# A change to a kernel

A Trainium2 kernel in raw Bass. Each change is traced through the code before it is run; then its result is given, and at the end why.

## The inputs

The reference program's inputs, by name, type and shape:

~~~text
x: float32 [8, 256, 512]
ctx_2048: float32 [8, 256, 512]
L0_xattn_Wq: float32 [512, 512]
L0_xattn_Wk: float32 [128, 512]
L0_xattn_Wv: float32 [128, 512]
L0_xattn_Wfc: float32 [512, 512]
L0_xattn_bfc: float32 [512]
L0_ffn_gate_weight: float32 [8, 512]
L0_ffn_gate_w: float32 [8, 352, 512]
L0_ffn_up_w: float32 [8, 352, 512]
L0_ffn_down_w: float32 [8, 512, 352]
L0_ffn_sh_gate_w: float32 [704, 512]
L0_ffn_sh_up_w: float32 [704, 512]
L0_ffn_sh_down_w: float32 [512, 704]
~~~

## The kernel

This version passes the check below. Parts that the changes do not touch are left out, as marked.

~~~python
from contextlib import ExitStack
import concourse.bass as bass
from concourse import mybir
F32 = mybir.dt.float32
BF16 = mybir.dt.bfloat16
I32 = mybir.dt.int32
ALU = mybir.AluOpType
ACT = mybir.ActivationFunctionType
AX = mybir.AxisListType
P = 128
D = 512
KD = D // P
BATCH, SEQ = 8, 256
T = BATCH * SEQ
TILES = T // P
HEADS, GROUPS, HD = 32, 8, 16
HPG = HEADS // GROUPS
SCALE = HD ** -0.5
EPS = 1e-5
NE, F = 8, 352
SH = 2
FT = [(0, 128), (128, 128), (256, 96)]
GU_W = KD * 2 * F
DN_W = len(FT) * D
SLOTS = 2 * T // P + NE - 1
BLOCKS, BT = 4, 512
TPB = BT // P
KQ = 1 + KD
# ... lines 29 to 32 left out
UH = HEADS // 2
UG = UH // HPG
UNITS = 2 * BATCH
FILLS = 4
VW = 32
FREE = 16
EARLY = TILES // 2
PA, PB, PC = SH * EARLY, SLOTS, SH * (TILES - EARLY)
def build(nc, x, ctxT, wqT, wkvT, wfcT, bfc, gwT, wgu, wdn, wdt, out):
# ... lines 42 to 45 left out
    v_dram = dram("v_dram", (TILES, P, GROUPS * VW))
    v_blocks = v_dram.rearrange("(n a) p c -> n p a c", a=TPB)
    neg_max = dram("neg_max", (UNITS, 3, 2 * UH, P), BF16)
# ... lines 49 to 56 left out
    out_tiles = out.rearrange("(t p) d -> t p d", p=P)
    slot_x_tiles = slot_x.rearrange("(t p) d -> t p d", p=P)
    slot_y_tiles = slot_y.rearrange("(t p) d -> t p d", p=P)
    with ExitStack() as ctx:
        def sb(name, shape, dt=F32):
            return ctx.enter_context(nc.sbuf_tensor("sb_" + name, shape, dt))
        def sem(name):
            return ctx.enter_context(nc.semaphore(name))
        bank = [ctx.enter_context(nc.psum_tensor(f"bank{i}", [P, 512], F32)) for i in range(8)]
        weights = sb("weights", [P, (NE + SH) * (GU_W + DN_W)])
        GU0, DN0 = 0, NE * GU_W
        SHGU0 = NE * (GU_W + DN_W)
        SHDN0 = SHGU0 + SH * GU_W
        def words(at, n):
            return weights[:, at:at + n]
        q_words, k_words, v_words, p_words = UH * SEQ // 2, UG * SEQ // 2, 2 * UG * VW, 2 * HPG * SEQ
        at = 0
        q_st = [words(at + s * q_words, q_words).bitcast(BF16).rearrange("p (h t) -> p h t", h=UH) for s in range(4)]
        at += 4 * q_words
        k_st = [words(at + s * k_words, k_words).bitcast(BF16).rearrange("p (g t) -> p g t", g=UG) for s in range(4)]
        at += 4 * k_words
        v_st = [words(at + s * v_words, v_words).rearrange("p (k g c) -> p k g c", k=2, g=UG) for s in range(4)]
        at += 4 * v_words
# ... lines 80 to 94 stand in the diff
        at += KD * 2 * P
        parts = [words(at + s * 768, 768).bitcast(BF16).rearrange("p (s t) -> p s t", s=3) for s in range(2)]
        at += 2 * 768
        rest = [words(at + s * BT, BT) for s in range(2)]
        at += 2 * BT
# ... lines 100 to 105 stand in the diff
        at += KD * D
        a_in = [words(at + s * D, D) for s in range(2)]
        at += 2 * D
        oT = [words(at + s * D, D).rearrange("p (k t) -> p k t", k=KD) for s in range(2)]
        at += 2 * D
        bfc_sb = words(at, D)
        at += D
        assert at == SHGU0
        assert P3_0 >= NE * GU_W
        rows = sb("rows", [P, 8 * D])
        def row(i):
            return rows[:, i * D:(i + 1) * D]
        ident = sb("ident", [P, P])
        tri = sb("tri", [P, P])
        ones = sb("ones", [P, P])
        lower = sb("lower", [P, NE, NE])
        iota_f = sb("iota_f", [P, SLOTS + 1])
        gw_sb = sb("gw_sb", [P, KD, NE])
        zero_row = sb("zero_row", [P, D])
        stats = sb("stats", [P, TPB, 6])
        mv = sb("mv", [P, TPB, 2])
        var_e = sb("var_e", [P, TPB])
        std = sb("std", [P, TPB])
        rs_a = sb("rs_a", [P, TPB])
        rs_b = sb("rs_b", [P, TPB])
        rstd = sb("rstd", [P, TPB])
        attn_u = [row(i).rearrange("p (q n) -> p q n", q=2) for i in range(2)]
        o_raw = [rows[:, 2 * D + s * SEQ:2 * D + (s + 1) * SEQ] for s in range(2)]
        mx = [rows[:, 3 * D + s * 2 * UH:3 * D + (s + 1) * 2 * UH].rearrange("p (h q) -> p h q", h=UH) for s in range(2)]
        o_rec = rows[:, 3 * D + 4 * UH:3 * D + 4 * UH + 2 * HPG].rearrange("p (q h) -> p q h", q=2)
# ... lines 136 to 141 stand in the diff
        cmp_a = rows[:, 4 * D:6 * D]
        cmp_b = rows[:, 6 * D:8 * D]
        h_sb = [sb(f"h{i}", [P, F]) for i in range(2)]
        sil = [sb(f"sil{i}", [P, F]) for i in range(2)]
        hT = [sb(f"hT{i}", [P, len(FT), P]) for i in range(2)]
        logits = sb("logits", [P, TILES, NE])
        score = sb("score", [P, TILES, NE])
        wsel = sb("wsel", [P, TILES, NE])
        sel = sb("sel", [P, TILES, NE])
        pos = sb("pos", [P, TILES, NE])
        run_a = sb("run_a", [P, TILES, NE])
        run_b = sb("run_b", [P, TILES, NE])
        t_tile = sb("t_tile", [P, 4, TILES])
        gmax = sb("gmax", [P, TILES, NE // 2])
        grank = sb("grank", [P, TILES, NE // 2])
        cnt = sb("cnt", [P, 6, NE])
        slot_e = sb("slot_e", [P, 2, SLOTS + 1])
        run_c = sb("run_c", [P, TILES])
        tile_cmp = sb("tile_cmp", [P, (SLOTS + 1) * NE])
        w1 = sb("w1", [P, TILES])
        w2 = sb("w2", [P, TILES])
        p1_i = sb("p1_i", [P, TILES], I32)
        p2_i = sb("p2_i", [P, TILES], I32)
        gu_off = sb("gu_off", [P, SLOTS + 1], I32)
        dn_off = sb("dn_off", [P, SLOTS + 1], I32)
        w_kv, w_q, w_fc, w_gate = sem("w_kv"), sem("w_q"), sem("w_fc"), sem("w_gate")
        w_shared, w_routed = sem("w_shared"), sem("w_routed")
        consts = sem("consts")
        zeroed = sem("zeroed")
        step = sem("step")
        pstep = sem("pstep")
        pool_passed, dve_passed = sem("pool_passed"), sem("dve_passed")
        x_ld = [sem(f"x_ld{s}") for s in range(2)]
        c_ld = [sem(f"c_ld{s}") for s in range(2)]
        var_done, std_done, ln_done = sem("var_done"), sem("std_done"), sem("ln_done")
        xT_ready, xT_free = sem("xT_ready"), sem("xT_free")
        kq_ready, v_ready, v_free = sem("kq_ready"), sem("v_ready"), sem("v_free")
        part1, rest_done, part3 = sem("part1"), sem("rest_done"), sem("part3")
        parts_st = [sem(f"parts_st{s}") for s in range(2)]
        v_st_dma = [sem(f"v_st_dma{s}") for s in range(2)]
# ... lines 182 to 188 stand in the diff
        st_ready, exp_done, pv_ready, pv_evac = sem("st_ready"), sem("exp_done"), sem("pv_ready"), sem("pv_evac")
        attn_done = sem("attn_done")
        attn_st = [sem(f"attn_st{s}") for s in range(2)]
        a_ld = [sem(f"a_ld{s}") for s in range(2)]
        r_ld = [sem(f"r_ld{s}") for s in range(2)]
        ota_ready, ota_evac, fc_ready, xb_done = sem("ota_ready"), sem("ota_evac"), sem("fc_ready"), sem("xb_done")
        x2_done, var2_done, std2_done, ln2_done = sem("x2_done"), sem("var2_done"), sem("std2_done"), sem("ln2_done")
        lnt_ready, lnt_evac, gate_ready, gate_evac = sem("lnt_ready"), sem("lnt_evac"), sem("gate_ready"), sem("gate_evac")
        x2_stored = [sem(f"x2_stored{s}") for s in range(2)]
        xn2_stored = [sem(f"xn2_stored{s}") for s in range(2)]
        lnt_stored = [sem(f"lnt_stored{s}") for s in range(2)]
        soft_in, soft_exp, sel_done, pre_ready, slots_done, offs_done = (
            sem("soft_in"), sem("soft_exp"), sem("sel_done"), sem("pre_ready"), sem("slots_done"), sem("offs_done"))
        sc_ld = [sem(f"sc_ld{s}") for s in range(2)]
        sc_st = [sem(f"sc_st{s}") for s in range(2)]
        sx_ld = [sem(f"sx_ld{s}") for s in range(2)]
        x2_ld = [sem(f"x2_ld{s}") for s in range(2)]
        base_st = [sem(f"base_st{s}") for s in range(2)]
        g_ready, u_ready, sil_done, h_done = sem("g_ready"), sem("u_ready"), sem("sil_done"), sem("h_done")
        ht_ready, ht_evac, dn_done, y_evac = sem("ht_ready"), sem("ht_evac"), sem("dn_done"), sem("y_evac")
        slot_ld = [sem(f"slot_ld{s}") for s in range(2)]
        xt_ready, xt_evac = sem("xt_ready"), sem("xt_evac")
# ... lines 211 to 216 left out
        YB0, YC0 = EARLY, EARLY + SLOTS
        GU_BANKS = [(0, 1), (2, 3)]
        Y_BANKS = [4, 5]
        HT_BANK, XT_BANK = 6, 7
        block = ctx.enter_context(nc.Block())
        @block.sync
        def _(sp):
            def load_block(n):
                s = n % 2
                if n >= 2:
                    sp.wait_ge(v_ready, n - 1)
                sp.dma_start(cxT[s], ctxT[n]).then_inc(c_ld[s], 16)
                if n >= 2:
                    sp.wait_ge(xT_ready, TPB * (n - 1))
                sp.dma_start(x_in[s], x_blocks[n]).then_inc(x_ld[s], 16)
            sp.dma_start(wkv_sb, wkvT).then_inc(w_kv, 16)
            load_block(0)
            sp.dma_start(wq_sb, wqT).then_inc(w_q, 16)
            load_block(1)
            def store_parts(n, l):
                sp.wait_ge(part3, KQ * n + l + 1)
                dst = k_parts if l == 0 else q_parts[:, (l - 1) * P:l * P]
# ... lines 239 to 253 stand in the diff
                        q_st[s][HD * i:HD * (i + 1)],
                        q_parts[PARTS_Q[i], half * UH * HD:(half + 1) * UH * HD, bass.ds(b * SEQ, SEQ)]
                        .rearrange("(h d) t -> d h t", d=HD)).then_inc(st_ld[s], 16)
                    sp.dma_start(
                        k_st[s][HD * i:HD * (i + 1)],
                        k_parts[PARTS_K[i], half * UG * HD:(half + 1) * UG * HD, bass.ds(b * SEQ, SEQ)]
                        .rearrange("(g d) t -> d g t", d=HD)).then_inc(st_ld[s], 16)
                for kt in range(2):
# ... lines 262 to 267 stand in the diff
                             neg_max[bass.ds(v, 1)].rearrange("o s r c -> (o s) (r c)")).then_inc(nm_in[s], 16)
            def store_attn(u, b, half, n):
# ... lines 270 to 282 stand in the diff
                sp.dma_start(words(dn, 2 * D), wdn[e]).then_inc(w_shared, 16)
                sp.dma_start(words(dn + 2 * D, D)[0:FT[2][1]], wdt[e]).then_inc(w_shared, 16)
            with sp.Fori(0, 3) as i:
                sp.dma_start(slot_x_tiles[bass.ds(i * (SLOTS // 3), SLOTS // 3)].rearrange("t p d -> p t d"),
                             zero_row[:].unsqueeze(1).broadcast_to([P, SLOTS // 3, D])).then_inc(zeroed, 16)
                for r in range(4):
                    u = i * 4 + (1 + r)
# ... lines 290 to 300 stand in the diff
                sp.dma_start(a_in[s], attn_dram[bass.ds(b, 1), s].rearrange("o p d -> (o p) d")).then_inc(a_ld[s], 16)
            def load_res_rows(b, s):
                sp.dma_start(res_in[s], x_tiles[bass.ds(b * 2 + s, 1)].rearrange("o p d -> (o p) d")).then_inc(r_ld[s], 16)
            def load_gate_up(e, s):
                half = GU_W // 2
                sp.dma_start(weights[:, bass.ds(e * GU_W + (GU0 + s * half), half)],
                             wgu[bass.ds(e, 1), :, s * half:(s + 1) * half].rearrange("o p n -> (o p) n")
                             ).then_inc(w_routed, 16)
            def tile_of(dram_tiles, t):
                return dram_tiles[bass.ds(t, 1)].rearrange("o p d -> (o p) d")
            def store_lnT(t, s):
                sp.wait_ge(lnt_evac, t + 1)
                sp.dma_start(tile_of(xnT_dram, t), lnT[s]).then_inc(lnt_stored[s], 16)
            def store_x2(t, s):
                sp.wait_ge(x2_done, t + 1)
                sp.dma_start(tile_of(x2_dram, t), x2_sb[s]).then_inc(x2_stored[s], 16)
            def store_xn2(t, s):
                sp.wait_ge(ln2_done, t + 1)
                sp.dma_start(tile_of(xn2_dram, t), xn2_sb[s]).then_inc(xn2_stored[s], 16)
            for s in range(2):
                load_attn(0, s)
                load_res_rows(0, s)
# ... lines 323 to 353 left out
            for s in range(2):
                sp.wait_ge(lnt_stored[s], FREE + 16 * TILES // 2)
                sp.wait_ge(x2_stored[s], FREE + 16 * TILES // 2)
                sp.wait_ge(xn2_stored[s], FREE + 16 * TILES // 2)
# ... lines 358 to 370 left out
            def load_down(e):
                dn = DN0 + e * DN_W
# ... lines 373 to 433 left out
        def _(pool):
# ... lines 435 to 454 left out
            def cut(n, i, s, l):
                par = (KQ * s + l) % 2
                pool.wait_ge(rest_done, KQ * n + (KQ + l + 1))
                pool.sem_inc(pool_passed, 1)
                nc.gpsimd.tensor_copy(parts[par][:, 1, :], rest[par]).then_inc(pstep, 1)
                pool.wait_ge(pstep, KQ * n + (7 + l + 1))
                nc.gpsimd.tensor_tensor(parts[par][:, 2, :], rest[par], parts[par][:, 1, :],
                                        ALU.subtract).then_inc(part3, 1)
            with pool.Fori(0, BLOCKS // 2) as i:
                for s in range(2):
                    for l in range(KQ):
                        cut(i * 2 + s, i, s, l)
            pool.wait_ge(part3, KQ * BLOCKS)
            for s in range(4):
                nc.gpsimd.memset(k_st[s][STACK:ROWS], 1.0).then_inc(kones, 1)
            pstep0 = 7 + KQ * BLOCKS
            def cut_max(v, par):
                pool.wait_ge(nm_rest_done, v + 1)
                pool.sem_inc(pool_passed, 1)
                nc.gpsimd.tensor_copy(nm[par][:, 1, :], nm_rest[par]).then_inc(pstep, 1)
                pool.wait_ge(pstep, v + (pstep0 + 1))
                nc.gpsimd.tensor_tensor(nm[par][:, 2, :], nm_rest[par], nm[par][:, 1, :],
                                        ALU.subtract).then_inc(nm_done, 1)
                pool.wait_ge(nm_done, v + 1)
                pool.sem_inc(pool_passed, 1)
                nc.gpsimd.dma_start(neg_max[bass.ds(v, 1)].rearrange("o s r c -> r (o s) c"),
                                    nm[par]).then_inc(nm_out[par], 16)
            with pool.Fori(0, UNITS // 2) as i:
# ... lines 483 to 498 left out
            for s in range(2):
                pool.wait_ge(y_st[s], FREE + 16 * ((SLOTS + 1 - s) // 2))
# ... lines 501 to 510 left out
        def _(act):
            for stored in parts_st + v_st_dma + lnt_stored:
                act.sem_inc(stored, FREE)
            act.wait_ge(consts, 2)
            def cut_first(n, i, s, l):
                par, uses = (KQ * s + l) % 2, (KQ * s + l) // 2
                act.wait_ge(kq_ready, KQ * n + (l + 1))
                act.wait_ge(parts_st[par], i * (16 * KQ) + (FREE + 16 * uses))
                nc.scalar.copy(parts[par][:, 0, :], bank[l][:]).then_inc(part1, 1)
            with act.Fori(0, BLOCKS // 2) as i:
                for s in range(2):
# ... lines 522 to 525 left out
                    act.wait_ge(v_ready, n + 1)
                    act.wait_ge(v_st_dma[s], i * 16 + FREE)
                    nc.scalar.copy(v_blk[s][:, :, :, 0:HD],
                                   bank[5][:].rearrange("p (a g c) -> p a g c", a=TPB, g=GROUPS)).then_inc(v_free, 1)
                    for a in range(TPB):
                        act.wait_ge(xT_ready, n * TPB + (a + 1))
                        nc.scalar.copy(xnT[s][:, :, a * P:(a + 1) * P],
                                       bank[6 + a % 2][:].rearrange("p (k t) -> p k t", k=KD)).then_inc(xT_free, 1)
                    act.wait_ge(v_free, n + 2)
                    act.dma_start(v_blocks[bass.ds(n, 1)].rearrange("o p a c -> (o p) a c"),
                                  v_blk[s].rearrange("p a g c -> p a (g c)")).then_inc(v_st_dma[s], 16)
                    for l in range(1, KQ):
                        cut_first(n, i, s, l)
            def attn_act(G, fill_G=True, first=False, evac=True, par=0):
                if fill_G:
                    for f in range(FILLS):
                        kt, pair = f // 2, f % 2
                        act.wait_ge(st_ready, G * FILLS + (f + 1))
                        if f == 0 and not first:
                            act.wait_ge(pv_ready, G - 1)
                        nc.scalar.activation(probs[par][:, kt, pair * 512:(pair + 1) * 512], bank[2 + f][:], ACT.Exp,
                                             scale=SCALE).then_inc(exp_done, 1)
                if evac:
# ... lines 549 to 555 stand in the diff
                for r in range(4 * UG):
                    attn_act(i * (4 * UG) + (UG + r), par=r % 2)
            with act.Fori(0, 3) as i:
                for j in range(UG):
                    attn_act(i * UG + (13 * UG + j), par=j % 2)
            attn_act(UNITS * UG, fill_G=False, par=0)
            def ot_evac(t, s):
                act.wait_ge(ota_ready, t + 1)
                nc.scalar.copy(oT[s], bank[s][:].rearrange("p (k t) -> p k t", k=KD)).then_inc(ota_evac, 1)
            def lnt_out(t, s, stored):
                act.wait_ge(lnt_ready, t + 1)
                act.wait_ge(lnt_stored[s], stored * 16 + FREE)
                nc.scalar.copy(lnT[s], bank[4 + s][:]).then_inc(lnt_evac, 1)
            def gate_out(t, s):
                act.wait_ge(gate_ready, t + 1)
                nc.scalar.copy(logits[:, bass.ds(t, 1), :], bank[6 + s][:, 0:NE].unsqueeze(1)).then_inc(gate_evac, 1)
            def std2(t):
                act.wait_ge(var2_done, t + 1)
                nc.scalar.activation(std[:, 0:1], var_e[:, 0:1], ACT.Sqrt).then_inc(std2_done, 1)
            ot_evac(0, 0)
            for t in range(2):
                ot_evac(t + 1, (t + 1) % 2)
                std2(t)
# ... lines 579 to 595 left out
            def silu(w, par):
                act.wait_ge(g_ready, w + 1)
                if not (isinstance(w, int) and w < 2):
                    act.wait_ge(h_done, w - 1)
                nc.scalar.activation(sil[par][:], bank[GU_BANKS[par][0]][:, 0:F], ACT.Silu).then_inc(sil_done, 1)
            def ht_out(w, par):
                act.wait_ge(ht_ready, w + 1)
                if not (isinstance(w, int) and w < 2):
                    act.wait_ge(dn_done, w - 1)
                nc.scalar.copy(hT[par][:, 0:2, :], bank[HT_BANK][:, 0:2 * P].rearrange("p (j t) -> p j t", j=2))
                nc.scalar.copy(hT[par][0:FT[2][1], 2, :], bank[HT_BANK][0:FT[2][1], 2 * P:3 * P]).then_inc(ht_evac, 1)
# ... lines 607 to 616 left out
            assert TOTAL % 2 == 1
            ht_out(TOTAL - 1, 0)
        @block.tensor
        def _(pe):
            pe.wait_ge(consts, 2)
            pe.wait_ge(w_kv, 16)
            def project(l, n, lhs, rhs_):
                if not (isinstance(n, int) and n == 0):
                    pe.wait_ge(rest_done, n * KQ + (l + 1))
                for k in range(KD):
                    mm = nc.tensor.matmul(bank[l][:], lhs(k), rhs_[:, k, :], start=(k == 0), stop=(k == KD - 1))
                mm.then_inc(kq_ready, 1)
            with pe.Fori(0, BLOCKS // 2) as i:
                for s in range(2):
# ... lines 631 to 634 left out
                    for a in range(TPB):
                        for k in range(KD):
                            mm = nc.tensor.matmul(bank[5][:, a * P:(a + 1) * P], cxT[s][:, k, a * P:(a + 1) * P],
                                                  wkv_sb[:, k, P:2 * P], start=(k == 0), stop=(k == KD - 1))
                    mm.then_inc(v_ready, 1)
                    for a in range(TPB):
                        pe.wait_ge(ln_done, n * TPB + (a + 1))
                        pe.wait_ge(xT_free, n * TPB + (a + 1))
                        for k in range(KD):
                            tr = nc.tensor.transpose(bank[6 + a % 2][:, k * P:(k + 1) * P],
                                                     x_in[s][:, a, k * P:(k + 1) * P], ident[:])
                        tr.then_inc(xT_ready, 1)
                    pe.wait_ge(w_q, 16)
                    pe.wait_ge(xT_free, n * TPB + (2 + TPB))
                    for m in range(KD):
                        project(1 + m, n, lambda k: wq_sb[:, k, m * P:(m + 1) * P], xnT[s])
            pe.wait_ge(rest_done, KQ * (BLOCKS + 1))
            pe.wait_ge(xT_free, TILES + 2)
            pe.wait_ge(v_free, BLOCKS + 1)
            pe.wait_ge(kones, 4)
            def max_fill(v, s, j, f, first=False):
                qt, pair = f // 2, f % 2
                if not (first and j == 0 and f < 2):
                    pe.wait_ge(max_done, v * (FILLS * UG) + (FILLS * j + f - 1))
                for c in range(2):
                    mm = nc.tensor.matmul(bank[f % 2][:, c * SEQ:(c + 1) * SEQ],
# ... lines 661 to 670 stand in the diff
                if not first:
                    pe.wait_ge(exp_done, G * FILLS + (f + 1 - FILLS))
                nc.tensor.matmul(bank[2 + f][:], k_st[s][0:ROWS, j, kt * P:(kt + 1) * P],
                                 q_st[s][0:ROWS, HPG * j + 2 * pair:HPG * j + 2 * pair + 2, :]
                                 .rearrange("p h t -> p (h t)"), start=True, stop=True).then_inc(st_ready, 1)
            def pv_part(G, s, j, f):
# ... lines 677 to 701 stand in the diff
                for j in range(UG):
                    G = u * UG + j
                    for f in range(FILLS):
                        if has_max:
                            max_fill(u + 2, sv, j, f)
                        score_fill(G, s, j, f, first=(first and j == 0))
                        if j > 0:
# ... lines 709 to 737 stand in the diff
                pe.wait_ge(a_ld[s], n * 16 + 16)
                if not (isinstance(t, int) and t < 2):
                    pe.wait_ge(ota_evac, t - 1)
                for k in range(KD):
                    tr = nc.tensor.transpose(bank[s][:, k * P:(k + 1) * P], a_in[s][:, k * P:(k + 1) * P], ident[:])
                tr.then_inc(ota_ready, 1)
            def out_project(t, s):
                pe.wait_ge(ota_evac, t + 1)
                if not (isinstance(t, int) and t < 2):
                    pe.wait_ge(x2_done, t - 1)
                for k in range(KD):
                    mm = nc.tensor.matmul(bank[2 + s][:], oT[s][:, k, :], wfc_sb[:, k, :],
                                          start=(k == 0), stop=(k == KD - 1))
                mm.then_inc(fc_ready, 1)
            def ln_transpose(t, s):
                pe.wait_ge(ln2_done, t + 1)
                if not (isinstance(t, int) and t < 2):
                    pe.wait_ge(lnt_evac, t - 1)
                for k in range(KD):
                    tr = nc.tensor.transpose(bank[4 + s][:, k * P:(k + 1) * P], xn2_sb[s][:, k * P:(k + 1) * P],
                                             ident[:])
                tr.then_inc(lnt_ready, 1)
            def gate(t, s):
                pe.wait_ge(lnt_evac, t + 1)
                if not (isinstance(t, int) and t < 2):
                    pe.wait_ge(gate_evac, t - 1)
                for k in range(KD):
                    mm = nc.tensor.matmul(bank[6 + s][:, 0:NE], lnT[s][:, k * P:(k + 1) * P], gw_sb[:, k, :],
                                          start=(k == 0), stop=(k == KD - 1))
                mm.then_inc(gate_ready, 1)
# ... lines 768 to 793 left out
            pe.wait_ge(w_shared, 16 * 3 * SH)
            def gate_up(w, par, x_T, gu):
                if not (isinstance(w, int) and w < 2):
                    pe.wait_ge(h_done, w - 1)
                for which, ready in ((0, g_ready), (1, u_ready)):
                    for k in range(KD):
                        mm = nc.tensor.matmul(bank[GU_BANKS[par][which]][:, 0:F], x_T[:, k * P:(k + 1) * P],
                                              gu(k, which), start=(k == 0), stop=(k == KD - 1))
                    mm.then_inc(ready, 1)
            def down(w, par, n, ypar, dn, begin=True, end=True):
# ... lines 804 to 809 left out
                if begin and not (isinstance(n, int) and n < 2):
                    pe.wait_ge(y_evac, n - 1)
                for j, (f0, fs) in enumerate(FT):
                    mm = nc.tensor.matmul(bank[Y_BANKS[ypar]][:], hT[par][0:fs, j, :], dn(j, fs),
                                          start=(begin and j == 0), stop=(end and j == len(FT) - 1))
                mm.then_inc(dn_done, 1)
            def shared_gu(c):
                return lambda k, which: words(SHGU0 + c * GU_W + (2 * k + which) * F, F)
            def shared_dn(c):
                return lambda j, fs: words(SHDN0 + c * DN_W + j * D, D)[0:fs]
            def routed_gu(m):
                off = pe.value_load(gu_off[0:1, bass.ds(m, 1)], min_val=0, max_val=(NE - 1) * GU_W)
                return lambda k, which: weights[:, bass.ds(off + (GU0 + (2 * k + which) * F), F)]
            def routed_dn(m):
                off = pe.value_load(dn_off[0:1, bass.ds(m, 1)], min_val=0, max_val=(NE - 1) * DN_W)
# ... lines 825 to 850 left out
            def slot_transpose(m, s, n):
                pe.wait_ge(slot_ld[s], n * 16 + 16)
                if not (isinstance(m, int) and m == 0):
# ... lines 854 to 903 left out
        def _(dve):
            def chain(start):
                count = [0]
                def link(ins, relay=False):
# ... lines 908 to 910 left out
                    if relay:
                        dve.sem_inc(dve_passed, 1)
# ... lines 913 to 921 left out
            dve.sem_inc(xT_free, 2)
            dve.sem_inc(rest_done, KQ)
            dve.sem_inc(v_free, 1)
            for stored in attn_st + x2_stored + xn2_stored + y_st:
                dve.sem_inc(stored, FREE)
            LN_STEPS = 7
            with dve.Fori(0, BLOCKS // 2) as i:
                for s in range(2):
# ... lines 930 to 933 left out
                        st = nc.vector.bn_stats(stats[:, a, :], x_in[s][:, a, :])
                    link(st, relay=True)
                    for a in range(TPB):
                        st = nc.vector.bn_aggr(mv[:, a, :], stats[:, a, :])
                    link(st)
                    nc.vector.tensor_scalar(var_e[:], mv[:, :, 1], EPS, None, ALU.add).then_inc(var_done, 1)
                    dve.wait_ge(std_done, n + 1)
                    newton(link, TPB)
                    for a in range(TPB):
                        nc.vector.tensor_scalar(x_in[s][:, a, :], x_in[s][:, a, :], mv[:, a, 0:1], rstd[:, a:a + 1],
                                                ALU.subtract, ALU.mult).then_inc(ln_done, 1)
                    for l in range(KQ):
                        par = (KQ * s + l) % 2
                        dve.wait_ge(part1, n * KQ + (l + 1))
                        nc.vector.tensor_tensor(rest[par], bank[l][:], parts[par][:, 0, :],
                                                ALU.subtract).then_inc(rest_done, 1)
            links = BLOCKS * LN_STEPS
            def reduce(v, par, j, f):
                qt, pair = f // 2, f % 2
                dve.wait_ge(max_ready, v * (FILLS * UG) + (FILLS * j + f + 1))
                nc.vector.tensor_reduce(mx[par][:, HPG * j + 2 * pair:HPG * j + 2 * pair + 2, qt:qt + 1],
                                        bank[f % 2][:].rearrange("p (c k) -> p c k", c=2), AX.X,
# ... lines 956 to 969 stand in the diff
                    dve.wait_ge(attn_st[half], b * 16 + FREE)
                src = bank[7][:, 0:2 * P].rearrange("p (q h c) -> p q h c", q=2, c=VW)
                nc.vector.reciprocal(o_rec, src[:, :, :, HD]).then_inc(rec_done, 1)
                dve.wait_ge(rec_done, G + 1)
                nc.vector.tensor_tensor(
# ... lines 975 to 1006 stand in the diff
                link = chain(t * 7 + links)
                dve.wait_ge(fc_ready, t + 1)
                dve.wait_ge(xb_done, t + 1)
                dve.wait_ge(x2_stored[s], n * 16 + FREE)
                nc.vector.tensor_tensor(x2_sb[s], bank[2 + s][:], res_in[s], ALU.add).then_inc(x2_done, 1)
                dve.wait_ge(x2_done, t + 1)
                link(nc.vector.bn_stats(stats[:, 0, :], x2_sb[s]), relay=True)
                link(nc.vector.bn_aggr(mv[:, 0, :], stats[:, 0, :]))
                nc.vector.tensor_scalar(var_e[:, 0:1], mv[:, 0, 1:2], EPS, None, ALU.add).then_inc(var2_done, 1)
                dve.wait_ge(std2_done, t + 1)
                newton(link, 1)
                dve.wait_ge(xn2_stored[s], n * 16 + FREE)
                nc.vector.tensor_scalar(xn2_sb[s], x2_sb[s], mv[:, 0, 0:1], rstd[:, 0:1],
                                        ALU.subtract, ALU.mult).then_inc(ln2_done, 1)
            with dve.Fori(0, TILES // 2) as i:
                for s in range(2):
                    residual_norm(i * 2 + s, s, i)
            link = route_link = chain(links + 7 * TILES)
            def bc(ap, axis, n):
                shape = list(ap.shape)
                return ap.unsqueeze(axis).broadcast_to(shape[:axis] + [n] + shape[axis:])
            def hidden(w, par):
                dve.wait_ge(u_ready, w + 1)
                dve.wait_ge(sil_done, w + 1)
                if not (isinstance(w, int) and w < 2):
# ... lines 1032 to 1051 left out
            def choose():
                for s in range(2):
                    dve.wait_ge(xn2_stored[s], FREE + 16 * TILES // 2)
                    dve.wait_ge(lnt_stored[s], FREE + 16 * TILES // 2)
# ... lines 1056 to 1065 left out
            def place():
# ... lines 1067 to 1106 left out
                nc.vector.tensor_scalar(gu_off[:], slot_e[:, 0, :], float(GU_W), None, ALU.mult)
                nc.vector.tensor_scalar(dn_off[:], slot_e[:, 0, :], float(DN_W), None, ALU.mult).then_inc(offs_done, 1)
# ... lines 1109 to 1129 left out
            def slot_result(m, s, n):
                dve.wait_ge(dn_done, m + (B0 + 1))
                dve.wait_ge(y_st[s], n * 16 + FREE)
# ... lines 1133 to 1188 left out
def _inputs(x, ctx, Wq, Wk, Wv, Wfc, bfc, gate, gate_w, up_w, down_w, sh_gate, sh_up, sh_down):
# ... lines 1190 to 1192 left out
    ctxT = np.ascontiguousarray(ctx.reshape(T, D).T.reshape(KD, P, BLOCKS, BT).transpose(2, 1, 0, 3))
    gates = np.concatenate([gate_w, sh_gate.reshape(SH, F, D)])
    ups = np.concatenate([up_w, sh_up.reshape(SH, F, D)])
    gu = np.stack([gates, ups], 1)
    gu = gu.reshape(NE + SH, 2, F, KD, P).transpose(0, 4, 3, 1, 2).reshape(NE + SH, P, GU_W)
    downs = np.concatenate([down_w, sh_down.reshape(D, SH, F).transpose(1, 0, 2)]).transpose(0, 2, 1)
    dn = downs[:, 0:2 * P].reshape(NE + SH, 2, P, D).transpose(0, 2, 1, 3).reshape(NE + SH, P, 2 * D)
# ... lines 1200 to 1206 left out
def kernel(x, ctx_2048, L0_xattn_Wq, L0_xattn_Wk, L0_xattn_Wv, L0_xattn_Wfc, L0_xattn_bfc, L0_ffn_gate_weight,
# ... lines 1208 to 1220 left out
    return got.results[0]["out"].reshape(BATCH, SEQ, D)
~~~

## The check

Each version is built for the chip and then run in the instruction-level simulator with its race detector on. The run must end, and the outputs must be finite and agree with the reference within bounds. A version can fail by a data race, a semaphore race, a deadlock, NaN or inf, wrong values, a read of memory that it has not written, or a refusal by the build. The simulator fills memory that was never written with NaN and refuses most reads of bytes that still belong to an earlier tile.

## Change 1, to the kernel above

~~~diff
--- before.py
+++ after.py
@@ -80,15 +80,12 @@
         probs = [words(at + s * p_words, p_words).rearrange("p (k n) -> p k n", k=2) for s in range(2)]
         at += 2 * p_words
         p2_end = at
-        at = 0
         x_in = [words(at + s * TPB * D, TPB * D).rearrange("p (a d) -> p a d", a=TPB) for s in range(2)]
         at += 2 * TPB * D
         xnT = [words(at + s * KD * BT, KD * BT).rearrange("p (k t) -> p k t", k=KD) for s in range(2)]
         at += 2 * KD * BT
         cxT = [words(at + s * KD * BT, KD * BT).rearrange("p (k t) -> p k t", k=KD) for s in range(2)]
         at += 2 * KD * BT
-        assert at <= p2_end
-        at = p2_end
         wq_sb = words(at, KD * D).rearrange("p (k n) -> p k n", k=KD)
         at += KD * D
         wkv_sb = words(at, KD * 2 * P).rearrange("p (k n) -> p k n", k=KD)
@@ -100,6 +97,7 @@
         v_blk = [words(at + s * TPB * GROUPS * VW, TPB * GROUPS * VW)
                  .rearrange("p (a g c) -> p a g c", a=TPB, g=GROUPS) for s in range(2)]
         at += 2 * TPB * GROUPS * VW
+        assert at <= SHGU0 + SH * (GU_W + DN_W)
         at = SHGU0 - (KD * D + 4 * D + D)
         P3_0 = at
         wfc_sb = words(at, KD * D).rearrange("p (k n) -> p k n", k=KD)
@@ -136,6 +134,7 @@
         nm = [rows[0:2 * UH, 4 * D + s * 192:4 * D + (s + 1) * 192].bitcast(BF16)
               .rearrange("p (s t) -> p s t", s=3) for s in range(2)]
         nm_rest = [rows[0:2 * UH, 5 * D + s * P:5 * D + (s + 1) * P] for s in range(2)]
+        MXT = 2 * P
         res_in, x2_sb, xn2_sb = [row(0), row(1)], [row(2), row(3)], [row(4), row(5)]
         lnT = [row(6), row(7)]
         tok_in, xT, mid, late = [row(0), row(1)], [row(2), row(3)], [row(4), row(5)], [row(6), row(7)]
@@ -182,7 +181,7 @@
         st_ld = [sem(f"st_ld{s}") for s in range(4)]
         kones = sem("kones")
         max_ready, max_done, mxt_ready = sem("max_ready"), sem("max_done"), sem("mxt_ready")
-        ot_used, ot_ready = sem("ot_used"), sem("ot_ready")
+        ot_ready = sem("ot_ready")
         nm_first, nm_rest_done, nm_done, rec_done = sem("nm_first"), sem("nm_rest_done"), sem("nm_done"), sem("rec_done")
         nm_out = [sem(f"nm_out{s}") for s in range(2)]
         nm_in = [sem(f"nm_in{s}") for s in range(4)]
@@ -239,15 +238,6 @@
                 par = (KQ * n + l) % 2
                 sp.dma_start(dst[:, :, n * BT:(n + 1) * BT].rearrange("s p t -> p s t"),
                              parts[par]).then_inc(parts_st[par], 16)
-            for n in range(BLOCKS):
-                if n + 2 < BLOCKS:
-                    load_block(n + 2)
-                for l in range(KQ):
-                    store_parts(n, l)
-            for s in range(2):
-                sp.wait_ge(parts_st[s], FREE + 16 * BLOCKS * KQ // 2)
-                sp.wait_ge(v_st_dma[s], FREE + 16 * BLOCKS // 2)
-            sp.wait_ge(kq_ready, KQ * BLOCKS)
             def load_unit(b, half, s):
                 for i in range(len(PARTS_Q)):
                     sp.dma_start(
@@ -262,6 +252,22 @@
                     sp.dma_start(v_st[s][:, kt, :, :].rearrange("p g c -> p (g c)"),
                                  v_dram[bass.ds(b * 2 + kt, 1), :, half * UG * VW:(half + 1) * UG * VW]
                                  .rearrange("o p c -> (o p) c")).then_inc(st_ld[s], 16)
+            for n in range(BLOCKS):
+                if n + 2 < BLOCKS:
+                    load_block(n + 2)
+                if n == 2:
+                    sp.wait_ge(parts_st[0], FREE + 16 * ((KQ + 1) // 2))
+                    sp.wait_ge(parts_st[1], FREE + 16 * (KQ // 2))
+                    sp.wait_ge(v_st_dma[0], FREE + 16)
+                for l in range(KQ):
+                    store_parts(n, l)
+                    if n >= 2 and l in (1, 3):
+                        u = 2 * (n - 2) + l // 2
+                        load_unit(u // 2, u % 2, u)
+            for s in range(2):
+                sp.wait_ge(parts_st[s], FREE + 16 * BLOCKS * KQ // 2)
+                sp.wait_ge(v_st_dma[s], FREE + 16 * BLOCKS // 2)
+            sp.wait_ge(kq_ready, KQ * BLOCKS)
             def neg_max_rows(v, s, par, n):
                 sp.wait_ge(nm_out[par], 16 * (n + 1))
                 sp.dma_start(q_st[s][STACK:ROWS].rearrange("p h t -> p (h t)"),
@@ -270,13 +276,11 @@
                 sp.wait_ge(attn_done, UG * (u + 1))
                 sp.dma_start(attn_dram[bass.ds(b, 1), :, :, half * UG * HPG * HD:(half + 1) * UG * HPG * HD]
                              .rearrange("o q p c -> p (o q) c"), attn_u[half]).then_inc(attn_st[half], 16)
-            for u in range(4):
-                load_unit(u // 2, u % 2, u % 4)
             sp.dma_start(wfc_sb, wfcT).then_inc(w_fc, 16)
             sp.dma_start(bfc_sb, bfc.partition_broadcast(P)).then_inc(w_fc, 16)
             sp.dma_start(gw_sb[:], gwT).then_inc(w_gate, 16)
-            for v in range(3):
-                neg_max_rows(v, v % 4, v % 2, v // 2)
+            for v in range(2):
+                neg_max_rows(v, v, v, 0)
             for e in range(NE, NE + SH):
                 gu, dn = SHGU0 + (e - NE) * GU_W, SHDN0 + (e - NE) * DN_W
                 sp.dma_start(words(gu, GU_W), wgu[e]).then_inc(w_shared, 16)
@@ -290,11 +294,11 @@
                     sp.wait_ge(pv_ready, u * UG)
                     load_unit(i * 2 + (4 + r) // 2, r % 2, r % 4)
                     store_attn(i * 4 + r, i * 2 + r // 2, r % 2, None)
-                    neg_max_rows(i * 4 + (3 + r), (3 + r) % 4, (3 + r) % 2, i * 2 + (3 + r) // 2)
+                    neg_max_rows(i * 4 + (2 + r), (2 + r) % 4, (2 + r) % 2, i * 2 + (2 + r) // 2)
             for u in range(12, 16):
                 store_attn(u, u // 2, u % 2, None)
-                if u == 12:
-                    neg_max_rows(15, 3, 1, 7)
+                if u < 14:
+                    neg_max_rows(u + 2, (u + 2) % 4, u % 2, 7)
             for s in range(2):
                 sp.wait_ge(attn_st[s], FREE + 16 * BATCH)
             def load_attn(b, s):
@@ -549,7 +553,7 @@
                     act.wait_ge(pv_ready, G)
                     if not first:
                         act.wait_ge(ot_ready, G - 2)
-                    nc.scalar.copy(o_raw[1 - par], bank[6][:, 0:SEQ]).then_inc(pv_evac, 1)
+                    nc.scalar.copy(o_raw[1 - par], bank[6][:, (1 - par) * SEQ:(2 - par) * SEQ]).then_inc(pv_evac, 1)
             for G in range(UG):
                 attn_act(G, first=(G < 3), evac=(G > 0), par=G % 2)
             with act.Fori(0, 3) as i:
@@ -661,10 +665,11 @@
                                           q_st[s][0:STACK, HPG * j + 2 * pair + c, qt * P:(qt + 1) * P],
                                           k_st[s][0:STACK, j, :], start=True, stop=True)
                 mm.then_inc(max_ready, 1)
-            def max_transpose(v, par, uses):
+            def max_transpose(v, par):
                 pe.wait_ge(max_done, v * (FILLS * UG) + FILLS * UG)
-                pe.wait_ge(ot_used, uses)
-                nc.tensor.transpose(bank[7][0:2 * UH, 0:P], mx[par].rearrange("p h q -> p (h q)"),
+                if not (isinstance(v, int) and v == 0):
+                    pe.wait_ge(nm_rest_done, v)
+                nc.tensor.transpose(bank[7][0:2 * UH, MXT:MXT + P], mx[par].rearrange("p h q -> p (h q)"),
                                     ident[:]).then_inc(mxt_ready, 1)
             def score_fill(G, s, j, f, first=False):
                 kt, pair = f // 2, f % 2
@@ -677,25 +682,26 @@
                 kt = f // 2
                 if f == 0:
                     pe.wait_ge(exp_done, G * FILLS + FILLS)
-                    pe.wait_ge(pv_evac, G)
+                    if not (isinstance(G, int) and G < 2):
+                        pe.wait_ge(pv_evac, G - 1)
                 for c in (2 * (f % 2), 2 * (f % 2) + 1):
-                    mm = nc.tensor.matmul(bank[6][VW * c:VW * (c + 1), 0:SEQ], v_st[s][:, kt, j, :],
+                    mm = nc.tensor.matmul(bank[6][VW * c:VW * (c + 1), (j % 2) * SEQ:(j % 2 + 1) * SEQ], v_st[s][:, kt, j, :],
                                           probs[j % 2][:, kt, c * SEQ:(c + 1) * SEQ],
                                           start=(kt == 0), stop=(kt == 1), tile_position=(0, VW * c))
                 if f == FILLS - 1:
                     mm.then_inc(pv_ready, 1)
-            def attn_transpose(G, par, uses):
+            def attn_transpose(G, par):
                 pe.wait_ge(pv_evac, G + 1)
-                pe.wait_ge(ot_used, uses)
+                if not (isinstance(G, int) and G == 0):
+                    pe.wait_ge(attn_done, G)
                 for qt in range(2):
                     tr = nc.tensor.transpose(bank[7][:, qt * P:(qt + 1) * P], o_raw[par][:, qt * P:(qt + 1) * P],
                                              ident[:])
                 tr.then_inc(ot_ready, 1)
             def unit_ready(v, s, n):
                 pe.wait_ge(st_ld[s], (n + 1) * (16 * (2 * len(PARTS_Q) + 2)))
-            def attn_step(u, s, n, has_max=True, first=False, uses0=None):
+            def attn_step(u, s, n, has_max=True, first=False, last=False):
                 sv = (s + 2) % 4
-                uses0 = u * 5 if uses0 is None else uses0
                 if has_max:
                     unit_ready(u + 2, sv, n + (s + 2) // 4)
                 pe.wait_ge(nm_in[s], (n + 1) * 16)
@@ -709,29 +715,30 @@
                             pv_part(G - 1, s, j - 1, f)
                         elif not first:
                             pv_part(G - 1, (s - 1) % 4, UG - 1, f)
+                        if j == 0 and f == 1 and not last:
+                            max_transpose(u + 1, (s + 1) % 2)
                         if f == 2 and not (first and j < 2):
-                            attn_transpose(G - 2, j % 2, uses0 + j)
-                if has_max:
-                    max_transpose(u + 2, s % 2, uses0 + 4)
+                            attn_transpose(G - 2, j % 2)
             for v in range(2):
                 unit_ready(v, v, 0)
                 for j in range(UG):
                     for f in range(FILLS):
                         max_fill(v, v, j, f, first=(v == 0))
-                max_transpose(v, v, v)
+                        if v == 1 and j == 0 and f == 1:
+                            max_transpose(0, 0)
             attn_step(0, 0, 0, first=True)
             with pe.Fori(0, 3) as i:
                 for r in range(4):
                     attn_step(i * 4 + (1 + r), (1 + r) % 4, i + (1 + r) // 4)
             attn_step(13, 1, 3)
             attn_step(14, 2, 3, has_max=False)
-            attn_step(15, 3, 3, has_max=False, uses0=74)
+            attn_step(15, 3, 3, has_max=False, last=True)
             LAST = UNITS * UG - 1
             for f in range(FILLS):
                 pv_part(LAST, 3, UG - 1, f)
-            attn_transpose(LAST - 1, 0, LAST - 1 + UNITS)
-            attn_transpose(LAST, 1, LAST + UNITS)
-            pe.wait_ge(ot_used, LAST + 1 + UNITS)
+            attn_transpose(LAST - 1, 0)
+            attn_transpose(LAST, 1)
+            pe.wait_ge(attn_done, LAST + 1)
             pe.wait_ge(w_fc, 16)
             pe.wait_ge(w_gate, 16)
             def ot_transpose(t, s, n):
@@ -956,14 +963,13 @@
                                         ALU.max).then_inc(max_done, 1)
             def neg_max_part(v, par, n):
                 dve.wait_ge(mxt_ready, v + 1)
-                dve.wait_ge(nm_out[par], n * 16)
-                nc.vector.tensor_scalar(nm[par][:, 0, :], bank[7][0:2 * UH, 0:P], -1.0, None,
+                if not (isinstance(n, int) and n == 0):
+                    dve.wait_ge(nm_out[par], n * 16)
+                nc.vector.tensor_scalar(nm[par][:, 0, :], bank[7][0:2 * UH, MXT:MXT + P], -1.0, None,
                                         ALU.mult).then_inc(nm_first, 1)
                 dve.wait_ge(nm_first, v + 1)
-                nc.vector.scalar_tensor_tensor(nm_rest[par], bank[7][0:2 * UH, 0:P], -1.0, nm[par][:, 0, :],
+                nc.vector.scalar_tensor_tensor(nm_rest[par], bank[7][0:2 * UH, MXT:MXT + P], -1.0, nm[par][:, 0, :],
                                                ALU.mult, ALU.subtract).then_inc(nm_rest_done, 1)
-                dve.wait_ge(nm_rest_done, v + 1)
-                dve.sem_inc(ot_used, 1)
             def normalise(G, half, b, j):
                 dve.wait_ge(ot_ready, G + 1)
                 if j == 0:
@@ -975,32 +981,31 @@
                     attn_u[half][:, :, j * HPG * HD:(j + 1) * HPG * HD].rearrange("p q (h d) -> p q h d", d=HD),
                     src[:, :, :, 0:HD], o_rec.unsqueeze(3).broadcast_to([P, 2, HPG, HD]),
                     ALU.mult).then_inc(attn_done, 1)
-                dve.wait_ge(attn_done, G + 1)
-                dve.sem_inc(ot_used, 1)
-            def attn_step(u, par, n, has_max=True, first=False):
+            def attn_step(u, par, n, has_max=True, first=False, last=False):
                 for j in range(UG):
                     for f in range(FILLS):
                         if has_max:
                             reduce(u + 2, par, j, f)
+                        if j == 0 and f == 1 and not last:
+                            neg_max_part(u + 1, 1 - par, n + par)
                     if not (first and j < 2):
                         if j < 2:
                             normalise(u * UG + (j - 2), 1 - par, n - 1 + par, j + 2)
                         else:
                             normalise(u * UG + (j - 2), par, n, j - 2)
-                if has_max:
-                    neg_max_part(u + 2, par, n + 1)
             for v in range(2):
                 for j in range(UG):
                     for f in range(FILLS):
                         reduce(v, v, j, f)
-                neg_max_part(v, v, 0)
+                        if v == 1 and j == 0 and f == 1:
+                            neg_max_part(0, 0, 0)
             attn_step(0, 0, 0, first=True)
             with dve.Fori(0, 3) as i:
                 for r in range(4):
                     attn_step(i * 4 + (1 + r), (1 + r) % 2, i * 2 + (1 + r) // 2)
             attn_step(13, 1, 6)
             attn_step(14, 0, 7, has_max=False)
-            attn_step(15, 1, 7, has_max=False)
+            attn_step(15, 1, 7, has_max=False, last=True)
             for G in (UNITS * UG - 2, UNITS * UG - 1):
                 normalise(G, 1, 7, G % UG)
             def residual_norm(t, s, n):
~~~

### Trace

1. Hunks in order.
   - `x_in`, `xnT` and `cxT` no longer restart at word 0. They follow `p2_end`, and a new assert bounds `v_blk`.
   - `MXT = 256` is added, and `ot_used` is dropped.
   - On `sp`, `load_unit` for units 0 to 3 moves into blocks 2 and 3 of phase 1. `neg_max_rows` is now issued for unit u+2 instead of u+3.
   - On `act`, the copy from `bank[6]` reads half `1 - par`.
   - On `pe`, `max_transpose` goes to `bank[7]` columns 256:384 and moves to step u, j=0, f=1. `pv_part` writes alternating halves of `bank[6]` and waits for `pv_evac` one lower. `attn_transpose` waits for `attn_done`.
   - On `dve`, `neg_max_part` reads the new columns and moves with its producer. The `ot_used` increments are gone.

2. Space.
   - GU_W = 2816, DN_W = 1536, SHGU0 = 34816, and the limit is 34816 + 8704 = 43520 words.
   - q 8192, k 2048, v 1024 and probs 4096 give `p2_end` = 15360.
   - x_in, xnT and cxT add 4096 each, giving 27648. wq gives 29696, wkv 30720, parts 32256, rest 33280 and v_blk 35328.
   - That is below 43520, so the assert holds.

3. New overlaps: is `wfc_sb` (30208 to 32256) loaded over live `wkv_sb` or `parts`?
   - The load follows `sp.wait_ge(kq_ready, KQ * BLOCKS)` and the full `parts_st` and `v_st_dma` waits. The last projections follow the V matmuls and transposes in TensorE order.
   - `bfc_sb` (34304 up) and the first shared weights (34816 up) overlap only `v_blk`, whose stores were waited for.
   - `rest` was last read before the final `part3`. These overlaps are ordered.

4. Early `load_unit`: units 0 to 3 are batches 0 and 1, tokens 0 to 511, all in block 0.
   - Block 0 has parts stores l=0,2,4 on semaphore 0 and l=1,3 on semaphore 1. The waits are FREE+48 and FREE+32.
   - Could a store of block 1 fill in for one of these? `act.wait_ge(parts_st[par], i * (16 * KQ) + (FREE + 16 * uses))` holds the next write of that buffer until the earlier store has its full count. Only one store per semaphore is in flight.
   - V tiles 0 to 3 are block 0, covered by `v_st_dma[0] >= FREE + 16`.
   - Emission: n=2 gives u=0,1 and n=3 gives u=2,3. The destinations no longer alias phase 1 buffers. This closes.

5. Deadlock trace.
   - Step 1 of `pe` needs `nm_in[1]`, from unit 1's transpose in step 0, j=0.
   - Step 2 needs `neg_max_rows(2)`, issued after `store_attn(0)`. That waits for `attn_done >= 4`, and the transposes for G=2,3 are in step 1, j=0,1. Unit 2's maximum transpose is in step 1 too.
   - Middle trip i=1, r=2: `sp` issues unit 8 after storing unit 6. Storing unit 6 needs only step 7, and step 8 consumes unit 8.
   - End: u=12 issues unit 14 and u=13 issues unit 15, both with n=7. No cycle appears.

6. `nm` and `mx` reuse.
   - DVE step 1 calls `neg_max_part(2, 0, 1)`, waiting for `nm_out[0] >= 16`. Step 13 calls (14, 0, 7) and step 14 calls (15, 1, 7), all equal to v//2.
   - `mx[(u+1)%2]` is next written in step u+1, after `neg_max_part(u+1)` has waited for `mxt_ready`. Values are intact.

7. `bank[6]` bytes and bits.
   - Group G writes half G%2. `pe.wait_ge(pv_evac, G - 1)` means groups 0 to G-2 were copied, so the same half is free. ACT reads half `1 - par`, the parity of G-1, and the final call reads half 1 for G=63.
   - Does `start` on one half harm the other? The Trainium skill's PSUM page says first_mm clears the bits of the whole bank in the quadrant, but group G-1 has already finished its kt=1. The data stays. Values are right.

8. `bank[6]` as a bank: can TensorE write one half while ScalarE reads the other?
   - In `attn_act(G)` ACT issues four exponentials, then copies G-1. PE's `pv_part(G)` waits for `exp_done >= 4G+4` and `pv_evac >= G-1`.
   - Take G=10: `exp_done` reaches 44 and `pv_evac` is at least 9 (groups 0 to 8). ACT then runs the copy of group 9 from columns 256:512 of partitions 0 to 127. PE may start `pv_part(10)` into columns 0:256 as soon as those exponentials finish.
   - The copy of group 9 raises `pv_evac` to 10, which is not awaited. No other wait in `pv_part` or `score_fill` covers it: `exp_done` is raised before the copy.
   - The old wait, `pv_evac >= G`, did cover it.
   - The PSUM page says any two engines on the same bank and 32-partition quadrant collide, disjoint columns included. This is an unordered write and read in all four quadrants.

9. `bank[7]`: is the maximum transpose ordered with `normalise`?
   - Step u=5: `max_transpose(6)` waits for `max_done >= 112` and `nm_rest_done >= 6`. DVE finishes the last reduce of unit 6 in step 4, j=3, and only then runs `normalise(17)`, reading `bank[7]` columns 0:256. PE may write columns 256:384 on partitions 0 to 31 meanwhile.
   - The reverse also occurs. `attn_transpose(18)` waits for `attn_done >= 18`, reached before DVE's `neg_max_part(6)` reads columns 256:384. That read can meet the transpose's write.
   - The removed `ot_used` waits ordered both pairs. Bytes are disjoint, but bank and quadrant 0 are shared.

10. Remaining operands: DVE still has one PSUM tensor input in `scalar_tensor_tensor`, since `nm[par]` is in SBUF. Columns 256:384 fit the bank, and the fp32 transposes keep their dtype. Nothing is refused.

11. Weighing. Addresses, counts, values and progress all hold at byte level. What fails is bank exclusion: `bank[6]` between PE and ACT, where the exponentials release PE just as the copy begins, so overlap is the normal schedule; then `bank[7]` between PE and DVE. The check counts a bank conflict as a data race, and the `bank[6]` pair would be met first, early in phase 2. The doubt is whether disjoint columns of one bank are reported. The forecast is a data race by PSUM bank conflict.

Verdict before the run: it fails with a data race (chance of passing: 31 in 100).

### Result

The version failed with a data race.

~~~text
PsumBankConflict: PSUM bank conflict (core 0): PE WRITE(bank6) and the earlier Activation READ(bank6) both use PSUM bank 6, partitions 0-31, and nothing orders them: the earlier instruction is Activation instruction #57 and engine PE is only synchronized with Activation instructions through #56.
Prior Instruction I-1439 : ACT TensorCopy wait:S[pv_ready]>=1 out=[dt.float32@sb_rows_set+1024:[[4096, 128], [1, 256]]] in=[dt.float32@bank6_set:[[512, 128], [1, 256]]]  update:S[pv_evac]++1
Current Instruction I-2477 :  PE Matmult wait:S[exp_done]>=8 out=[dt.float32@bank6_set+256:[[512, 32], [1, 256]]] in=[dt.float32@sb_weights_set+13312:[[43520, 128], [1, 256]], dt.float32@sb_weights_set+10272:[[43520, 128], [1, 32]]] start_tensor_calc=True stop_tensor_calc=False tile_size=(128, 32) tile_position=(0, 0) 
~~~

## Trying a fix

Step 8 found it: instruction I-2477 is `pv_part(1)`, released by `exp_done` >= 8, and I-1439 is the copy of group 0. PE knows Activation only through #56; the copy is #57. Restore `pv_evac >= G`, and order step 9's `bank[7]` pairs with existing counts.

~~~diff
--- before.py
+++ after.py
@@ -670,4 +670,6 @@
                 if not (isinstance(v, int) and v == 0):
                     pe.wait_ge(nm_rest_done, v)
+                if not (isinstance(v, int) and v < 2):
+                    pe.wait_ge(attn_done, v * UG - (UG + 2))
                 nc.tensor.transpose(bank[7][0:2 * UH, MXT:MXT + P], mx[par].rearrange("p h q -> p (h q)"),
                                     ident[:]).then_inc(mxt_ready, 1)
@@ -683,6 +685,5 @@
                 if f == 0:
                     pe.wait_ge(exp_done, G * FILLS + FILLS)
-                    if not (isinstance(G, int) and G < 2):
-                        pe.wait_ge(pv_evac, G - 1)
+                    pe.wait_ge(pv_evac, G)
                 for c in (2 * (f % 2), 2 * (f % 2) + 1):
                     mm = nc.tensor.matmul(bank[6][VW * c:VW * (c + 1), (j % 2) * SEQ:(j % 2 + 1) * SEQ], v_st[s][:, kt, j, :],
@@ -719,4 +720,6 @@
                             max_transpose(u + 1, (s + 1) % 2)
                         if f == 2 and not (first and j < 2):
+                            if not last:
+                                pe.wait_ge(nm_rest_done, u + 2)
                             attn_transpose(G - 2, j % 2)
             for v in range(2):
~~~

The copy of group G-1 now precedes `pv_part(G)`. Before `max_transpose(v)`, transposes through group 4v-7 have been issued, so `attn_done >= 4v-6` covers their reads; before `attn_transpose` in step u, `nm_rest_done >= u+2` covers `neg_max_part(u+1)`. DVE reaches both counts without needing the held instruction. Step 15 adds no maximum and skips the wait. The risk is a hidden fault in the early loads or new overlaps, partly in left-out lines; a pass is likelier. Chance of passing: 86 in 100.

The patched version passed the check.

The pass confirms that no unordered bank access or deadlock remains in the simulator; the patched version was not run on a chip. The restored wait cures `bank[6]` and gives up the overlap of copy and `pv_part`, so the alternating halves stay but buy nothing. The two `bank[7]` waits follow from the code, but no run tested them alone. For j > 0 the `nm_rest_done` wait only repeats what j = 0 awaited, except in the first step.

## Why change 1 failed

The deciding rule is in the Trainium skill's PSUM page: two engines on one bank and 32-partition quadrant collide, even on disjoint columns. Halves separate bytes, not banks. Before the change, `pe.wait_ge(pv_evac, G)` protected `bank[6]`, and the `ot_used` counts protected `bank[7]`.

On a chip the harm comes where the accesses overlap: the page reports `PSUM_COLLISION`, status 1004, and mostly wrong data for the colliding reader.

The trace in hindsight. The forecast was right. Step 8 decided it, worked at G=10; the run met the same pair in the first groups, where even the lower wait is skipped. The result settles the doubt in step 11: disjoint columns of one bank are reported. Step 9's second fault, `bank[7]` between PE and DVE, follows from the code, but no message names it. The patched version removes it: `pe.wait_ge(attn_done, v * UG - (UG + 2))` needs 18 for v=6, so `normalise(17)` is finished, and `pe.wait_ge(nm_rest_done, u + 2)` needs 7 in step 5, so `neg_max_part(6)` precedes `attn_transpose(18)`. The verdict needed no left-out line.

To carry over. When buffers are made to share one PSUM bank, or a wait that guards a bank is loosened or removed, check that any two accesses by different engines to that bank and quadrant are still ordered, whatever the columns.
